# A change to a kernel

A Trainium2 kernel in raw Bass. Each change is traced through the code before it is run; then its result is given, and at the end why.

## The inputs

From the reference program:

~~~python
kernel_name = 'mk_adaln_ffn_d1_seqx_r2_9d275b'
~~~

The reference program's inputs, by name, type and shape:

~~~text
x: float32 [16, 512, 512]
fside_16xSxS_0: float32 [16, 512, 512]
cond_64: float32 [16, 64]
mask_BxS_bk0: bool [16, 512]
L0_cond_g_in: float32 [512]
L0_cond_null_attn_bias: float32 [16]
L0_cond_Wq: float32 [512, 1024]
L0_cond_Wkv: float32 [512, 128]
L0_cond_Wo: float32 [1024, 512]
L0_cond_g_out: float32 [512]
L0_ffn_norm_weight: float32 [512]
L0_ffn_router_weight: float32 [16, 512]
L0_ffn_router_bias: float32 [16]
L0_ffn_fc1_weight: float32 [16, 2048, 512]
L0_ffn_fc1_bias: float32 [16, 2048]
L0_ffn_fc2_weight: float32 [16, 512, 2048]
L0_ffn_fc2_bias: float32 [16, 512]
~~~

## The kernel

This version passes the check below. Parts that the changes do not touch are left out, as marked.

~~~python
from contextlib import ExitStack
import concourse.bass as bass
import concourse.mybir as mybir
from concourse.alu_op_type import AluOpType as ALU
F32 = mybir.dt.float32
F32R = mybir.dt.float32r
BF16 = mybir.dt.bfloat16
I32 = mybir.dt.int32
U32 = mybir.dt.uint32
U8 = mybir.dt.uint8
I16 = mybir.dt.int16
U16 = mybir.dt.uint16
ACT = mybir.ActivationFunctionType
AX_X = mybir.AxisListType.X
P = 128
B, S, D = 16, 512, 512
H, DH = 16, 64
E, F = 16, 2048
N = B * S
NT = N // P
QT = S // P
KD = D // P
KO = H * DH // P
CAP = N // E
CT = CAP // P
# ... lines 26 to 30 left out
MASKED = -1e30
NONE = NT
# ... lines 33 to 35 left out
EP = E + 2
# ... lines 37 to 53 left out
    def __init__(self, eng, sem, base=0):
        self.eng, self.sem, self.base, self.n = eng, sem, base, 0
    def inc(self, instruction):
        instruction.then_inc(self.sem, 1)
        self.n += 1
    def wait(self):
        self.eng.wait_ge(self.sem, self.base + self.n)
# ... lines 61 to 67 left out
def alone(eng, passed):
    eng.sem_inc(passed, 1)
def make_lists(nc, ctx, io, keep):
    with ExitStack() as scope:
        def sb(name, shape, dt=F32):
            return scope.enter_context(nc.sbuf_tensor("lists_" + name, shape, dt))
        def sem(name):
            return ctx.enter_context(nc.semaphore("lists_" + name))
# ... lines 76 to 182 left out
                step.inc(nc.vector.tensor_scalar(keep["unseen"][:, :], seen[:, :], -1.0, 1.0, ALU.mult, ALU.add))
# ... lines 184 to 223 left out
def attend(nc, ctx, io, keep):
    with ExitStack() as scope:
        def sb(name, shape, dt=F32):
            return scope.enter_context(nc.sbuf_tensor("attend_" + name, shape, dt))
        signals = keep["signals"]
        cleared = [s for name in list(ATTEND_SIGNALS)[:CLEARED] for s in signals[name]]
        def sem(name):
            return signals[name][0]
# ... lines 232 to 268 left out
        bank = [scope.enter_context(nc.psum_tensor(f"attend_bank{n}", [P, 512], F32)) for n in range(8)]
# ... lines 270 to 308 left out
        null_in, begun, passed = sem("null_in"), sem("begun"), sem("passed")
        CONSTANTS = 9
        ident, half = keep["ident"], keep["half"]
# ... lines 312 to 330 left out
        with nc.Block() as block:
# ... lines 332 to 843 left out
            def _(pe):
# ... lines 845 to 881 left out
                def products(n, b):
# ... lines 883 to 885 left out
                    for t in range(2):
                        place = slice(DH - t * DH, 3 * DH - t * DH)
                        heads = slice(8 * b + t, 8 * b + 8, 2)
                        last = matmul3(nc, b_pv[b][:, :], (v_hi[:, place], v_lo[:, place]),
# ... lines 890 to 895 left out
                def project(n):
# ... lines 897 to 900 left out
                    for k in range(KO):
                        last = matmul3(nc, b_o[:, :], (oT_hi[:, k, :], oT_lo[:, k, :]),
# ... lines 903 to 906 left out
                def logits(n):
                    done(pe, xnT_copied, n)
                    for k in range(KD):
                        last = nc.tensor.matmul(b_lg[:, 0:E], xnT[:, k, :], keep["router_wT"][:, k, :],
# ... lines 911 to 1068 left out
def route_and_experts(nc, ctx, io, keep):
    HALF = CAP // 2
# ... lines 1071 to 1075 left out
    J = NT // (P // E)
    L = P // E
    W = J * P
    HW = W // 2
    ROUNDS = 16
    HALVES = ROUNDS // 2
    CUT = 384
# ... lines 1083 to 1089 stand in the diff
            return scope.enter_context(nc.sbuf_tensor("experts_" + name, shape, dt))
        def sem(name):
            return ctx.enter_context(nc.semaphore("experts_" + name))
# ... lines 1093 to 1112 left out
        b2 = sb("b2_sb", [P, D])
        pos_a = sb("pos_a", [P, EP, NT], BF16)
        pos_b = sb("pos_b", [P, EP, NT], BF16)
# ... lines 1116 to 1128 stand in the diff
        chosen_sum = sb("chosen_sum", [P, CT])
        none_chosen = sb("none_chosen", [P, CT])
        next_weight = sb("next_weight", [P, CT])
        weight = sb("weight", [P, CT])
        warm = sb("warm", [P, 1])
        rows = sb("rows", [P, CT, D])
        y = sb("y_out", [P, CT, D])
        b_a, b_b, b_c = bank("b_a"), bank("b_b"), bank("b_c")
        b_y = [bank(f"b_y{c}") for c in range(CT)]
        b_turn = bank("b_turn")
# ... lines 1139 to 1160 left out
        base = sb("base", [P, 1])
        found = [sb("found_hi", [P, 1]), sb("found_lo", [P, 1])]
        share = sb("share", [P, 1])
        same_r, same_h, ident_r = [h_lo[:, 0, 0, n * P:(n + 1) * P] for n in range(3)]
        same_i, same, before = p1_copy[:, 0:P].bitcast(I32), p1_copy[:, P:2 * P], p5_copy[:, 0:P]
        tile_id = sb("tile_id", [P, NT])
# ... lines 1167 to 1172 stand in the diff
        val_turned, val_ready, key_ready, low_ready = sem("val_turned"), sem("val_ready"), sem("key_ready"), sem("low_ready")
        iota_ready, same_int, same_ready, before_ready = (
            sem("iota_ready"), sem("same_int"), sem("same_ready"), sem("before_ready"))
        counted_d, counted_a, summed = sem("counted_d"), sem("counted_a"), sem("summed")
        limit_ready, next_limit_ready, met_ready = sem("limit_ready"), sem("next_limit_ready"), sem("met_ready")
        shifted, exp_ready = sem("shifted"), sem("exp_ready")
        gt_ranked, eq_ranked, gt_summed, eq_summed = (
            sem("gt_ranked"), sem("eq_ranked"), sem("gt_summed"), sem("eq_summed"))
# ... lines 1181 to 1187 stand in the diff
        lg_by_row = lg.rearrange("p (j l e) -> p j l e", l=L, e=E)
        high = key.bitcast(I16).rearrange("p (w two) -> p w two", two=2)[:, :, 1]
# ... lines 1190 to 1199 left out
        s_done, w1_hi_done, w1_lo_done = sem("s_done"), sem("w1_hi_done"), sem("w1_lo_done")
# ... lines 1201 to 1205 left out
        hot_step, hot_ready, list_summed, name_ready, list_ready, list_moved = (
            sem("hot_step"), sem("hot_ready"), sem("list_summed"), sem("name_ready"), sem("list_ready"),
            sem("list_moved"))
        meta_in, rows_in, rows_id_ready, next_ready = sem("meta_in"), sem("rows_in"), sem("rows_id_ready"), sem("next_ready")
        ids_ready, weight_ready = sem("ids_ready"), sem("weight_ready")
        x_turned, x_raw_ready, t_ready = sem("x_turned"), sem("x_raw_ready"), sem("t_ready")
        x_hi_ready, x_lo_ready = sem("x_hi_ready"), sem("x_lo_ready")
        passed, x_copied = sem("passed"), sem("x_copied")
        def side_of(tensor, side, blocks):
            return tensor[:, bass.ds(side, 1), blocks, :, :].rearrange("p o b k t -> p (o b k t)")
        with nc.Block() as block:
            @block.sync
            def _(sp):
                def load_w1(chunk, slot):
                    sp.dma_start(w1_raw[:, slot, :, :].rearrange("p b n -> p (b n)"),
                                 io["w1"][bass.ds(chunk, 1), :, :].rearrange("o p n -> p (o n)"))\
                        .then_inc(w1_in[slot], 16)
                def load_w2(chunk, slot):
                    sp.dma_start(w2_raw[:, slot, :], io["w2"][bass.ds(chunk, 1), :, :].rearrange("o p n -> p (o n)"))\
                        .then_inc(w2_in[slot], 16)
                def load_b2(e):
                    sp.wait_ge(y_based, CT + e * CT)
                    sp.dma_start(b2[:, :], io["b2"][bass.ds(e, 1), :].to_broadcast([P, D])).then_inc(b2_in, 16)
                load_w1(0, 0)
                sp.dma_start(b1[:, :, :], io["b1"]).then_inc(b1_in, 16)
                load_w1(1, 1)
                load_w2(0, 0)
                load_w2(1, 1)
                sp.dma_start(io["out"].rearrange("(a n) d -> a (n d)", a=16),
# ... lines 1235 to 1247 stand in the diff
                    for q in range(1, Q + 1):
                        if q == 4:
                            load_b2(e)
                        sp.wait_ge(w1_lo_done, 2 * (e * Q + q + 2))
                        load_w1(e * Q + (q + 3), (q + 1) % 2)
                        sp.wait_ge(w2_lo_done, e * Q + q + 1)
                        load_w2(e * Q + (q + 2), q % 2)
                last = E - 1
                for q in range(1, Q):
# ... lines 1257 to 1259 left out
                    if g + 3 < G:
                        sp.wait_ge(w1_lo_done, 2 * (g + 2))
# ... lines 1262 to 1266 left out
            def _(pool):
                def weight_sums(turn, g, slot):
                    pool.wait_ge(w1_in[slot], (turn + 1) * 16)
                    if not (isinstance(g, int) and g < 2):
                        pool.wait_ge(w1_lo_done, (g - 1) * 2)
                    alone(pool, passed)
# ... lines 1273 to 1276 left out
                    pool.wait_ge(s_done, g * 4 + 1)
                    nc.gpsimd.tensor_tensor(s2, s1, a11, ALU.subtract).then_inc(s_done, 1)
# ... lines 1279 to 1306 stand in the diff
                            .then_inc(first_rows[c] if first else rows_in, 16)
                def keep_ids(n):
                    nc.gpsimd.tensor_copy(next_ids[:, :], ahead[:, TOKEN, :]).then_inc(next_ready, 1)
                def adopt(n):
                    pool.wait_ge(next_ready, 2 * (n + 1))
                    alone(pool, passed)
                    nc.gpsimd.tensor_copy(ids[:, :], next_ids[:, :]).then_inc(ids_ready, 1)
                    nc.gpsimd.tensor_copy(weight[:, :], next_weight[:, :]).then_inc(weight_ready, 1)
                    pool.wait_ge(weight_ready, n + 1)
                    pool.wait_ge(ids_ready, n + 1)
                    alone(pool, passed)
                def add_rows(n):
                    for c in range(CT):
                        pool.wait_ge(y_scaled, n * CT + c + 1)
                        alone(pool, passed)
                        pool.indirect_dma_start(io["out"], bass.IndirectOffsetOnAxis(ids[:, c:c + 1], 0), y[:, c, :],
                                                None, compute_op=ALU.add).then_inc(y_added, 16)
                pool.iota(same_i, [[1, P]], base=P, channel_multiplier=-1).then_inc(same_int, 1)
                pool.memset(zero, 0.0).then_inc(iota_ready, 1)
# ... lines 1326 to 1333 stand in the diff
                          allow_small_or_imprecise_dtypes=True).then_inc(iota_ready, 1)
                pool.iota(ids_b[:, :], [[2, LB]], base=1 - LB, channel_multiplier=0,
                          allow_small_or_imprecise_dtypes=True).then_inc(iota_ready, 1)
                pool.memset(pos_a[:, E:EP, :], -1.0).then_inc(iota_ready, 1)
                pool.memset(pos_b[:, E:EP, :], 0.0).then_inc(iota_ready, 1)
# ... lines 1339 to 1354 stand in the diff
                fetch_meta(0)
                keep_ids(0)
# ... lines 1357 to 1366 stand in the diff
                        if q == 7:
                            move_list(e + 2)
                        elif q == 8:
                            fetch_meta(e + 2)
                    add_rows(e)
# ... lines 1372 to 1377 stand in the diff
                pool.wait_ge(y_added, E * CT * 16)
                pool.wait_ge(meta_in, (E + 1) * CT * 16)
            @block.scalar
            def _(act):
                def split_w1_raw(turn, slot):
                    act.wait_ge(w1_in[slot], (turn + 1) * 16)
                    nc.scalar.activation(w1_hi[:, slot, 0:3, :], w1_raw[:, slot, 1:4, :], ACT.Copy).then_inc(w1_hi_done, 1)
                def split_w1_sums(g, slot):
                    act.wait_ge(s_done, (g + 1) * 4)
                    nc.scalar.activation(w1_hi[:, slot, 3:7, :], s_raw[:, slot, :, :], ACT.Copy)\
                        .then_inc(w1_hi_done, 1)
                def x_copy(n, k, source):
                    first = RAW_B12 if k < 2 else RAW_B22
                    act.wait_ge(x_turned, n * KD + k + 1)
# ... lines 1392 to 1394 left out
                def split_x_raw(n, side):
                    act.wait_ge(x_raw_ready, n * KD)
# ... lines 1397 to 1456 left out
                for a in range(2):
                    act.wait_ge(val_turned, a + 1)
                    nc.scalar.activation(val[:, a * HW:(a + 1) * HW], b_val[a][:, :], ACT.Copy).then_inc(val_ready, 1)
                act.wait_ge(key_ready, 2)
                for n in range(ROUNDS):
                    act.wait_ge(limit_ready, n + 1)
                    for k, cols, out in ((1, slice(0, W), slice(0, W)), (3, slice(CUT, W), slice(W, 2 * W - CUT))):
                        nc.scalar.activation(reached_a[:, out], searched(n)[:, cols], ACT.Sign, bias=limits(n)[:, k:k + 1],
                                             scale=-1.0, accum_out=count_a[:, k:k + 1]).then_inc(counted_a, 1)
                    if n == 1:
                        nc.scalar.activation(low, low_bits, ACT.Copy, scale=UNIT).then_inc(low_ready, 1)
# ... lines 1468 to 1470 left out
                    elif n == 8:
                        split_w1_raw(0, 0)
                    elif n == 9:
                        split_w1_sums(0, 0)
                    elif n == 10:
                        split_w1_raw(0, 1)
                    elif n == 11:
                        split_w1_sums(1, 1)
# ... lines 1479 to 1485 stand in the diff
                adopt_b1(0)
                act.wait_ge(x_turned, 1)
                first_raw(RAW_B11, b_b11[:, :])
                first_split(B11, b_b11[:, :])
                act.wait_ge(x_turned, 2)
                first_split(B21, b_b21[:, :])
                act.wait_ge(x_turned, 3)
                first_raw(RAW_B12, b_b12[:, :])
                act.wait_ge(x_turned, 4)
# ... lines 1495 to 1499 left out
                with act.Fori(0, E - 1) as e:
                    side = act.snap((e + 1) % 2)
                    for q in range(1, Q):
                        middle, end = (), ()
                        if q == 4:
                            middle = (lambda: x_copy(e + 1, 0, b_c),)
                            end = (lambda: x_copy(e + 1, 1, b_turn),)
                        elif q == 5:
                            middle = (lambda: x_copy(e + 1, 2, b_c),)
                            end = (lambda: x_copy(e + 1, 3, b_turn),)
                        elif q == 6:
                            middle = (lambda: split_x_raw(e + 1, side),)
                            end = (lambda: split_x_sums(e + 1, side),)
                        elif q == Q - 1:
                            end = (lambda: adopt_b1(e + 1),)
                        period(e, q, e * Q + q, e * (Q // 2) + q // 2, middle=middle, end=end)
                    period(e + 1, 0, e * Q + Q, e * (Q // 2) + Q // 2,
                           end=tuple(lambda c=c: scale_row(e, c) for c in range(CT)))
# ... lines 1518 to 1523 left out
            def _(dve):
                def split_w1(g, slot, part):
                    dve.wait_ge(w1_hi_done, g * 2 + part + 1)
                    of, source = ((slice(0, 3), w1_raw[:, slot, 1:4, :]), (slice(3, 7), s_raw[:, slot, :, :]))[part]
                    nc.vector.tensor_tensor(w1_lo[:, slot, of, :], source, f32(w1_hi[:, slot, of, :]), ALU.subtract)\
                        .then_inc(w1_lo_done, 1)
                def digit(of, n, tiles, times):
                    return of[:, bass.ds(n, 1), tiles].rearrange("p o t -> p t o")\
                        .to_broadcast([P, tiles.stop - tiles.start, times])
# ... lines 1533 to 1539 stand in the diff
                        nc.vector.tensor_tensor(hot_a[:, :, :], digit(pos_a, n, slice(0, NT), LA),
# ... lines 1541 to 1554 stand in the diff
                    nc.vector.tensor_tensor(hot_b[:, half, :], digit(pos_b, 0, half, LB),
                                            ids_b[:, :].unsqueeze(1).to_broadcast([P, NT // 2, LB]),
                                            ALU.is_equal).then_inc(first_hot, 1)
                    nc.vector.tensor_tensor(hot_a[:, half, :], digit(pos_a, 0, half, LA),
                                            ids_a[:, :].unsqueeze(1).to_broadcast([P, NT // 2, LA]),
                                            ALU.is_equal).then_inc(hot_ready, 1)
                    dve.wait_ge(first_hot, a + 1)
                    nc.vector.tensor_tensor(named[:, half, 0, :], hot_b[:, half, :],
                                            tile_ids[:, half].unsqueeze(2).to_broadcast([P, NT // 2, LB]),
                                            ALU.mult).then_inc(hot_ready, 1)
                def weigh(n):
                    dve.wait_ge(meta_in, (n + 1) * CT * 16)
                    nc.vector.tensor_reduce(chosen_sum[:, :], rows_meta[:, :, :], AX_X, ALU.add).then_inc(weight_step, 1)
                    dve.wait_ge(weight_step, n * 4 + 1)
                    nc.vector.tensor_scalar(none_chosen[:, :], chosen_sum[:, :], 0.0, None, ALU.is_equal).then_inc(weight_step, 1)
                    dve.wait_ge(weight_step, n * 4 + 2)
                    nc.vector.tensor_tensor(chosen_sum[:, :], chosen_sum[:, :], none_chosen[:, :], ALU.add).then_inc(weight_step, 1)
                    dve.wait_ge(weight_step, n * 4 + 3)
                    nc.vector.reciprocal(chosen_sum[:, :], chosen_sum[:, :]).then_inc(weight_step, 1)
                    dve.wait_ge(weight_step, n * 4 + 4)
                    if not (isinstance(n, int) and n == 0):
# ... lines 1576 to 1592 stand in the diff
                                            x_raw[:, RAW_B11:, :, :].rearrange("p b k t -> p (b k t)"),
                                            f32(side_of(x_hi, side, slice(B11, T1))), ALU.subtract).then_inc(x_lo_ready, 1)
                def split_x_sums(n, side):
                    dve.wait_ge(x_hi_ready, (n - 1) * 2 + 2)
                    nc.vector.tensor_tensor(side_of(x_lo, side, slice(T1, T4 + 1)),
                                            y[:, :, :].rearrange("p b n -> p (b n)"),
                                            f32(side_of(x_hi, side, slice(T1, T4 + 1))), ALU.subtract).then_inc(x_lo_ready, 1)
                def x_sum(out, k, left, right):
                    nc.vector.tensor_tensor(y[:, out - T1, k * HALF:(k + 1) * HALF], left, right, ALU.subtract)\
# ... lines 1602 to 1604 left out
                def first_sum(out, left, right):
                    nc.vector.tensor_tensor(y[:, out - T1, :], left, right, ALU.subtract).then_inc(t_ready, 2)
                def first_low(out, source, ready):
                    dve.wait_ge(first_hi, ready)
                    nc.vector.tensor_tensor(side_of(x_lo, 0, slice(out, out + 1)), source,
                                            f32(side_of(x_hi, 0, slice(out, out + 1))), ALU.subtract).then_inc(first_lo, 1)
                def x_first(n, k, source):
                    dve.wait_ge(x_raw_ready, (n - 1) * KD + k + 1)
                    x_sum(T1, k, source[:, 0:HALF], x_raw[:, RAW_B11, k, :])
                def x_others(n, k, source):
                    dve.wait_ge(x_raw_ready, (n - 1) * KD + k + 3)
# ... lines 1616 to 1661 left out
                soft = Count(dve, r_soft)
# ... lines 1663 to 1666 left out
                def shift(a):
                    soft.wait()
# ... lines 1669 to 1671 left out
                def total(a):
                    dve.wait_ge(exp_ready, 1)
                    t = tiles(a, 2)
                    soft.inc(nc.vector.tensor_reduce(row_sum[:, t], gate[:, t, :], AX_X, ALU.add))
                def invert():
                    soft.wait()
                    soft.inc(nc.vector.reciprocal(row_sum[:, :], row_sum[:, :]))
                def normalise(a):
                    soft.wait()
                    t = tiles(a, 4)
# ... lines 1682 to 1698 stand in the diff
                          13: (normalise, 2), 14: (normalise, 3), 15: (shares,)}
                def search(r):
# ... lines 1701 to 1703 left out
                    for k, cols, out in ((2, slice(0, W), slice(0, W)), (3, slice(0, CUT), slice(W, W + CUT))):
                        nc.vector.tensor_scalar(reached_d[:, out], data[:, cols], now[:, k:k + 1], None, ALU.is_ge, ALU.add,
                                                accum_out=count_d[:, k:k + 1]).then_inc(counted_d, 1)
                    if last_hi or last_lo:
                        nc.vector.tensor_scalar(base[:, :], now[:, 0:1], step_of(r) / 2, None, ALU.add).then_inc(next_limit_ready, 1)
                    else:
                        nc.vector.tensor_scalar(next_limit[:, :], ladder[:, :], step_of(r + 1), now[:, 0:1],
                                                ALU.mult, ALU.add).then_inc(next_limit_ready, 1)
# ... lines 1712 to 1770 left out
                nc.vector.scalar_tensor_tensor(flag_g, rank_g, b_gt[:, 0:1], greater, ALU.add, ALU.mult).then_inc(flag_ready, 1)
                dve.wait_ge(eq_summed, 1)
                for a in range(2):
                    cols = slice(a * HW, (a + 1) * HW)
                    nc.vector.scalar_tensor_tensor(flag_e[:, cols], rank_e[:, cols], b_eq[:, 0:1], equal[:, cols],
                                                   ALU.add, ALU.mult).then_inc(flag_ready, 1)
# ... lines 1777 to 1783 left out
                def chosen(a):
                    held = gate[:, tiles(a, 2), :].rearrange("p t e -> p (t e)")
                    nc.vector.scalar_tensor_tensor(held, b_pos[a][:, :], 0.0, held, ALU.is_lt, ALU.mult).then_inc(meta_ready, 1)
                first, others = slice(0, 1), slice(1, E)
                for a in range(2):
                    dve.wait_ge(pos_turned, a + 1)
                    step.inc(places(first, a))
                step.wait()
                soft.wait()
                digits(first)
# ... lines 1794 to 1800 stand in the diff
                    chosen(a)
                split_w1(0, 0, 1)
                step.wait()
                digits(others)
                for part in range(2):
                    split_w1(1, 1, part)
                hot(1, 0)
# ... lines 1808 to 1825 left out
                dve.sem_inc(y_based, CT)
                period(0, 0, ahead=False, end=(lambda: hot(1, 2),))
                def of_expert(e, side):
                    first = isinstance(e, int)
                    for q in range(1, Q):
                        middle, end = (), ()
                        if first and q == 1:
# ... lines 1833 to 1843 stand in the diff
                            end = (lambda: x_first(e + 1, 1, b_turn),)
                            if first:
                                end += (lambda: hot(e + 2, 2), lambda: hot(e + 2, 3))
                        elif q == 5:
                            middle = (lambda: x_others(e + 1, 0, b_c),)
                            end = (lambda: x_others(e + 1, 1, b_turn),)
                        elif q == 6:
                            middle = (lambda: name(e + 2),)
                            end = (lambda: split_x_raw(e + 1, side),)
                        elif q == 7:
                            middle = (lambda: split_x_sums(e + 1, side),)
                            if first:
                                end = (lambda: weigh(1),)
                        period(q, e * Q + q, middle=middle, end=end)
                    period(0, e * Q + Q, middle=(lambda: base_row(e, 0),),
                           end=tuple(lambda c=c: base_row(e, c) for c in range(1, CT)))
# ... lines 1860 to 1862 left out
                for q in range(1, Q):
                    period(q, (E - 1) * Q + q, ahead=q < Q - 1)
                for c in range(CT):
                    base_row(E - 1, c)
            @block.tensor
            def _(pe):
                def make_list(n):
                    first = isinstance(n, int) and n == 0
                    if not first:
                        pe.wait_ge(hot_ready, 4 + n)
                    for t in range(NT):
# ... lines 1874 to 1882 stand in the diff
                def turn(n, k, target):
                    if k == 0:
                        pe.wait_ge(rows_in, n * CT * 16)
                    for i, c in enumerate((2, 3, 0, 1)):
                        last = nc.tensor.transpose(target[:, i * P:(i + 1) * P], rows[:, c, k * P:(k + 1) * P],
                                                   keep["ident"][:, :])
                    last.then_inc(x_turned, 1)
                def product(target, slot, w, side, x, first, last_in):
                    for k in range(2):
                        cols = slice(k * P, (k + 1) * P)
# ... lines 1893 to 1895 left out
                        for i, (left, right) in enumerate(((left_hi, right_hi), (left_hi, right_lo), (left_lo, right_hi))):
                            last = nc.tensor.matmul(target[:, 0:HALF], left, right, start=first and k == 0 and i == 0,
                                                    stop=last_in and k == 1 and i == 2, skip_group_check=True)
                    last.then_inc(product_done, 1)
                def fc2(e, q, f, c):
                    slot = q % 2
                    if f == 0 and q == 0:
                        pe.wait_ge(y_based, e * CT + c + 1)
                    cols = slice(c * P, (c + 1) * P)
                    last = matmul3(nc, b_y[c][:, :], (h_hi[:, slot, f, cols], h_lo[:, slot, f, cols]),
# ... lines 1906 to 1917 left out
                def period(e, q, g, side, rows=None, after_c0=None, after_p4=None, turned=None):
# ... lines 1919 to 1948 left out
                    product(b_a, slot, A22, side, T4, False, True)
# ... lines 1950 to 1954 left out
                        fc2(*rows, 1, 3)
                def turn_next(n, k, g):
# ... lines 1957 to 1963 stand in the diff
                def list_after(n):
                    pe.wait_ge(t_ready, n * 8)
                    make_list(n)
                for j in range(J):
                    if j % 4 == 0:
                        pe.wait_ge(lg_ready, j // 4 + 1)
                    last = nc.tensor.transpose(b_val[j // 4][:, (j % 4) * P:(j % 4 + 1) * P],
                                               lg[:, j * P:(j + 1) * P], keep["ident"][:, :])
                    if j % 4 == 3:
                        last.then_inc(val_turned, 1)
                pe.wait_ge(same_ready, 3)
                for n in range(ROUNDS):
                    pe.wait_ge(counted_a, 2 * (n + 1))
                    nc.tensor.matmul(b_met[:, 0:4], same_h, count_a[:, :], start=True, stop=False)
# ... lines 1978 to 1984 stand in the diff
                nc.tensor.matmul(b_gt[:, 0:1], before, rank_g[:, W - 1:W], start=False, stop=True).then_inc(gt_summed, 1)
                nc.tensor.matmul(b_eq[:, 0:1], same, rank_g[:, W - 1:W], start=False, stop=False)
# ... lines 1987 to 1989 left out
                for j in range(J):
                    nc.tensor.matmul(b_pos[j // 4][:, (j % 4) * P:(j % 4 + 1) * P], flag_g[:, j * P:(j + 1) * P],
                                     ident_r, start=j % 4 == 0, stop=False, skip_group_check=True)
                for j in range(J):
                    if j % 4 == 0:
                        pe.wait_ge(flag_ready, j // 4 + 2)
                    last = nc.tensor.matmul(b_pos[j // 4][:, (j % 4) * P:(j % 4 + 1) * P], flag_e[:, j * P:(j + 1) * P],
                                            ident_r, start=False, stop=j % 4 == 3, skip_group_check=True)
                    if j % 4 == 3:
# ... lines 1999 to 2008 stand in the diff
                        last = nc.tensor.transpose(target[:, at:at + P], rows[:, c, k * P:(k + 1) * P], keep["ident"][:, :])
                        if c % 2 == 1 and k % 2 == 1:
                            last.then_inc(x_turned, 1)
                pe.wait_ge(w1_lo_done, 1)
                pe.wait_ge(first_lo, 1)
                product(b_a, 0, A11, 0, B11, True, False)
                pe.wait_ge(first_lo, 2)
                product(b_c, 0, A12, 0, B21, True, True)
                pe.wait_ge(w1_lo_done, 2)
# ... lines 2018 to 2031 left out
                def of_expert(e, side, next_side):
                    first = isinstance(e, int)
                    for q in range(1, Q):
                        after_c0, after_p4, turned = None, None, None
                        if first and q == 2:
                            after_c0 = lambda: make_list(1)
                        elif q in (4, 5):
                            after_c0 = lambda: turn_next(e + 1, (q - 4) * 2, e * Q + q)
                            if q == 5:
                                turned = lambda: pe.wait_ge(t_ready, (e + 1) * 8 + 1)
                            after_p4 = lambda: turn_next(e + 1, (q - 4) * 2 + 1, e * Q + q)
                        elif q == 6:
                            after_c0 = lambda: list_after(e + 2)
                            turned = lambda: pe.wait_ge(t_ready, (e + 1) * 8 + 5)
                        period(e, q, e * Q + q, side, (e, q - 1), after_c0, after_p4, turned)
                    period(e + 1, 0, e * Q + Q, next_side, (e, Q - 1))
# ... lines 2048 to 2056 left out
def program(nc, io):
    ctx = ExitStack()
    with ctx:
        def sb(name, shape, dt=F32):
            return ctx.enter_context(nc.sbuf_tensor(name, shape, dt))
        keep = {
            "ident": sb("ident", [P, P]),
            "logits": sb("logits", [P, NT + 1, E]),
            "unseen": sb("unseen_tiles", [P, NT]),
            "xn_filled": ctx.enter_context(nc.semaphore("xn_filled")),
            "xn_dram": nc.dram_tensor("xn_dram", [(NT + 1) * P, D], F32).ap(),
            "meta_dram": nc.dram_tensor("meta_dram", [N, E], F32).ap(),
            "weight_dram": nc.dram_tensor("weight_dram", [4 * KO, P], F32).ap(),
            "kl_dram": nc.dram_tensor("kl_dram", [NPAIR, KCOLS], I32).ap(),
# ... lines 2071 to 2134 left out
~~~

## The check

Each version is built for the chip and then run in the instruction-level simulator with its race detector on. The run must end, and the outputs must be finite and agree with the reference within bounds. A version can fail by a data race, a semaphore race, a deadlock, NaN or inf, wrong values, a read of memory that it has not written, or a refusal by the build. The simulator fills memory that was never written with NaN and refuses most reads of bytes that still belong to an earlier tile. The race detector takes semaphore waits and drains, with what follows from them, as order. Queue order serves between TensorE's matmuls and transposes, except in the row-tile case below; on another engine it does not order a compute instruction's write after an earlier compute instruction's read, whatever the distance. It also counts as data races, when nothing orders them, two engines on one PSUM bank and 32-partition quadrant, reads included; two matmuls from different row tiles of one tiling mode into one bank and quadrant; and two Pool instructions in which different Q7 cores both read or both write the same 16 partitions, the cores being counted from each operand's start partition. A wait on an engine's compute instruction covers its earlier compute instructions. Most reads of SBUF or PSUM bytes last written under another tensor's name are refused, padding included.

## Change 1, to the kernel above

~~~diff
--- before.py
+++ after.py
@@ -1083,7 +1083,7 @@
     UNIT = 2.0 ** -16
     LA, LB = 32, CAP // 32
     WHOLE = 1.5 * 2 ** 23
-    SOURCE, WEIGHT, TOKEN = range(3)
+    SOURCE, TOKEN = range(2)
     with ExitStack() as scope:
         scope.enter_context(nc.allow_low_precision(reason="counts are whole numbers up to 1024"))
         def sb(name, shape, dt=F32):
@@ -1116,13 +1116,17 @@
         ids_a = sb("ids_a", [P, LA], BF16)
         ids_b = sb("ids_b", [P, LB], BF16)
         tile_ids = sb("tile_ids", [P, NT], BF16)
-        from_ids = sb("from_ids", [P, NT], BF16)
         part_id = sb("part_id", [P, 1])
         hot_a = sb("hot_a", [P, NT, LA], BF16)
-        named = sb("named", [P, NT, 3, LB], BF16)
-        list_i = sb("list_i", [LA, LB // CT, 3, CT], I32)
+        named = sb("named", [P, NT, 2, LB], BF16)
+        list_i = sb("list_i", [LA, LB // CT, 2, CT], I32)
         name_f = sb("name_f", [LA, LB])
-        ahead = sb("ahead", [P, 3, CT], U32)
+        ahead = sb("ahead", [P, 2, CT], U32)
+        spread_to = sb("spread_to", [LA, LB // CT, P], BF16)
+        first_x = sb("first_x", [LA, 2, LB], BF16)
+        first_part_f = sb("first_part_f", [P, CT])
+        first_all = sb("first_all", [P, CT], I32)
+        name_all = sb("name_all", [LA, LB // CT, CT], I32)
         next_ids = sb("next_ids", [P, CT], U32)
         ids = sb("ids", [P, CT], U32)
         rows_meta = sb("rows_meta", [P, CT, E])
@@ -1167,6 +1171,7 @@
         source = sb("source", [P, NT])
         b_val, b_pos = b_y[0:2], b_y[2:4]
         b_met, b_gt, b_eq = b_a, b_b, b_c
+        b_spread = b_a
         b_b11, b_b21, b_b12, b_b22 = b_y[0], b_y[1], b_b, b_turn
         hot_b = zero.bitcast(BF16)[:, 0:NT * LB].rearrange("p (t b) -> p t b", b=LB)
         lg_ready = sem("lg_ready")
@@ -1181,7 +1186,9 @@
         flag_ready, pos_turned, meta_ready, meta_out = (
             sem("flag_ready"), sem("pos_turned"), sem("meta_ready"), sem("meta_out"))
         r_step, r_soft = sem("r_step"), sem("r_soft")
-        first_hot, first_from, first_part = sem("first_hot"), sem("first_from"), sem("first_part")
+        first_hot, first_part = sem("first_hot"), sem("first_part")
+        spread_ready, first_read, first_spread, first_taken, first_ids_ready = (
+            sem("spread_ready"), sem("first_read"), sem("first_spread"), sem("first_taken"), sem("first_ids_ready"))
         first_raw_ready, first_hi, first_lo, weight_step = sem("first_raw_ready"), sem("first_hi"), sem("first_lo"), sem("weight_step")
         first_rows = [sem(f"first_rows{c}") for c in range(CT)]
         by_row = keep["logits"][:, 0:NT, :].rearrange("p (l j) e -> p j l e", j=J)
@@ -1235,13 +1242,13 @@
                              io["x"].rearrange("(a n) d -> a (n d)", a=16)).then_inc(x_copied, 16)
                 sp.wait_ge(w1_lo_done, 2)
                 load_w1(2, 0)
+                sp.wait_ge(w1_lo_done, 4)
+                load_w1(3, 1)
                 sp.wait_ge(meta_ready, 2)
                 sp.wait_ge(x_turned, KD)
                 for n in range(L):
-                    sp.dma_start(keep["meta_dram"].rearrange("(p t) c -> p t c", t=NT)[:, n * J:(n + 1) * J, :],
+                    sp.dma_start(keep["meta_dram"].rearrange("(l j p) c -> p l j c", l=L, p=P)[:, n, :, :],
                                  gate[:, :, :].rearrange("p (j l) c -> p l j c", l=L)[:, n, :, :]).then_inc(meta_out, 16)
-                sp.wait_ge(w1_lo_done, 4)
-                load_w1(3, 1)
                 sp.wait_ge(w2_lo_done, 1)
                 load_w2(2, 0)
                 with sp.Fori(0, E - 1) as e:
@@ -1279,28 +1286,31 @@
                     pool.wait_ge(s_done, g * 4 + 3)
                     nc.gpsimd.tensor_tensor(s4, a12, s2, ALU.subtract).then_inc(s_done, 1)
                 def move_list(n):
-                    pool.wait_ge(list_ready, 3 * (n + 1))
+                    pool.wait_ge(list_ready, 2 * n)
                     alone(pool, passed)
                     pool.dma_start(ahead[:, :, :].rearrange("p f c -> p (f c)"),
                                    list_i[:, :, :, :].rearrange("a q f c -> a (q f c)").bitcast(U32)).then_inc(list_moved, 16)
                 def fetch_meta(n):
-                    pool.wait_ge(list_moved, (n + 1) * 16)
-                    alone(pool, passed)
                     if isinstance(n, int) and n == 0:
                         pool.wait_ge(meta_out, 16 * L)
+                        pool.wait_ge(first_ids_ready, 2)
                     else:
+                        pool.wait_ge(list_moved, n * 16)
+                        alone(pool, passed)
                         pool.wait_ge(next_ready, 2 * n)
-                        alone(pool, passed)
+                    alone(pool, passed)
                     for c in range(CT):
                         pool.indirect_dma_start(rows_meta[:, c, :], None, keep["meta_dram"],
-                                                bass.IndirectOffsetOnAxis(ahead[:, WEIGHT, c:c + 1], 0)).then_inc(meta_in, 16)
+                                                bass.IndirectOffsetOnAxis(ahead[:, TOKEN, c:c + 1], 0)).then_inc(meta_in, 16)
                 def fetch_rows(n):
-                    pool.wait_ge(list_moved, (n + 1) * 16)
+                    first = isinstance(n, int) and n == 0
+                    if first:
+                        pool.wait_ge(first_ids_ready, 1)
+                    else:
+                        pool.wait_ge(list_moved, n * 16)
+                        alone(pool, passed)
+                        pool.wait_ge(x_turned, n * KD)
                     alone(pool, passed)
-                    first = isinstance(n, int) and n == 0
-                    if not first:
-                        pool.wait_ge(x_turned, n * KD)
-                        alone(pool, passed)
                     for c in range(CT):
                         pool.indirect_dma_start(rows[:, c, :], None, keep["xn_dram"],
                                                 bass.IndirectOffsetOnAxis(ahead[:, SOURCE, c:c + 1], 0))\
@@ -1326,8 +1336,6 @@
                 pool.memset(share[:, :], -(CAP + 1.0) / L).then_inc(iota_ready, 1)
                 pool.iota(tile_id[:, :], [[1, J], [J, L]], base=0, channel_multiplier=0,
                           allow_small_or_imprecise_dtypes=True).then_inc(iota_ready, 1)
-                pool.iota(tile_ids[:, :], [[1, J], [J, L]], base=0, channel_multiplier=0,
-                          allow_small_or_imprecise_dtypes=True).then_inc(iota_ready, 1)
                 pool.iota(part_id[:, :], [[1, 1]], base=0, channel_multiplier=1,
                           allow_small_or_imprecise_dtypes=True).then_inc(iota_ready, 1)
                 pool.iota(ids_a[:, :], [[1, LA]], base=0, channel_multiplier=0,
@@ -1339,16 +1347,12 @@
                 pool.wait_ge(same_ready, 1)
                 pool.affine_select(out=before, in_=same, compare_op=ALU.is_gt, fill=0.0, base=0,
                                    pattern=[[1, P]], channel_multiplier=-1).then_inc(before_ready, 1)
+                pool.memset(spread_to[:, :, :], 1.0).then_inc(spread_ready, 1)
+                pool.wait_ge(spread_ready, 1)
+                pool.affine_select(out=spread_to[:, :, :], in_=spread_to[:, :, :], compare_op=ALU.is_equal, fill=0.0, base=0,
+                                   pattern=[[-1, LB // CT], [1, P]], channel_multiplier=-(LB // CT)).then_inc(spread_ready, 1)
                 weight_sums(0, 0, 0)
                 weight_sums(0, 1, 1)
-                for a in range(2):
-                    half = slice(a * NT // 2, (a + 1) * NT // 2)
-                    pool.wait_ge(first_hot, a + 1)
-                    alone(pool, passed)
-                    nc.gpsimd.tensor_tensor(named[:, half, 1, :], hot_b[:, half, :],
-                                            from_ids[:, half].unsqueeze(2).to_broadcast([P, NT // 2, LB]),
-                                            ALU.mult).then_inc(first_from, 1)
-                move_list(0)
                 fetch_rows(0)
                 weight_sums(1, 2, 0)
                 weight_sums(1, 3, 1)
@@ -1357,10 +1361,12 @@
                 pool.wait_ge(x_copied, 16)
                 weight_sums(2, 4, 0)
                 move_list(1)
-                fetch_meta(1)
-                adopt(0)
-                with pool.Fori(0, E - 1) as e:
+                def of_expert(e):
+                    first = isinstance(e, int)
                     fetch_rows(e + 1)
+                    if first:
+                        fetch_meta(1)
+                        adopt(0)
                     keep_ids(e + 1)
                     for q in range(3, Q + 2):
                         weight_sums(e * (Q // 2) + (q + 2) // 2, e * Q + (q + 2), q % 2)
@@ -1372,6 +1378,9 @@
                     weight_sums(e * (Q // 2) + (Q + 4) // 2, e * Q + (Q + 4), 0)
                     pool.wait_ge(y_added, (e + 1) * CT * 16)
                     adopt(e + 1)
+                of_expert(0)
+                with pool.Fori(1, E - 1) as e:
+                    of_expert(e)
                 for q in range(3, Q - 2):
                     weight_sums((E - 1) * (Q // 2) + (q + 2) // 2, (E - 1) * Q + q + 2, q % 2)
                 add_rows(E - 1)
@@ -1479,7 +1488,7 @@
                 for a in range(2):
                     half = slice(a * NT // 2, (a + 1) * NT // 2)
                     act.wait_ge(first_hot, a + 1)
-                    nc.scalar.activation(named[:, half, 2, :], hot_b[:, half, :], ACT.Copy, scale=part_id[:, 0:1])\
+                    nc.scalar.activation(named[:, half, 1, :], hot_b[:, half, :], ACT.Copy, scale=part_id[:, 0:1])\
                         .then_inc(first_part, 1)
                 act.wait_ge(b1_in, 16)
                 nc.scalar.activation(warm[:, :], b1[:, 0, 0:1], ACT.Gelu).then_inc(passed, 1)
@@ -1533,7 +1542,7 @@
                 def hot(n, part):
                     if part == 0:
                         dve.wait_ge(list_summed, n)
-                        nc.vector.tensor_tensor(named[:, :, 2, :], digit(pos_b, n, slice(0, NT), LB),
+                        nc.vector.tensor_tensor(named[:, :, 1, :], digit(pos_b, n, slice(0, NT), LB),
                                                 ids_b[:, :].unsqueeze(1).to_broadcast([P, NT, LB]),
                                                 ALU.is_equal).then_inc(hot_step, 1)
                     elif part == 1:
@@ -1541,14 +1550,13 @@
                                                 ids_a[:, :].unsqueeze(1).to_broadcast([P, NT, LA]),
                                                 ALU.is_equal).then_inc(hot_step, 1)
                     elif part == 2:
-                        dve.wait_ge(hot_step, (n - 1) * 4 + 1)
-                        for f, numbers in ((0, tile_ids), (1, from_ids)):
-                            nc.vector.tensor_tensor(named[:, :, f, :], named[:, :, 2, :],
-                                                    numbers[:, :].unsqueeze(2).to_broadcast([P, NT, LB]),
-                                                    ALU.mult).then_inc(hot_step, 1)
+                        dve.wait_ge(hot_step, (n - 1) * 3 + 1)
+                        nc.vector.tensor_tensor(named[:, :, 0, :], named[:, :, 1, :],
+                                                tile_ids[:, :].unsqueeze(2).to_broadcast([P, NT, LB]),
+                                                ALU.mult).then_inc(hot_step, 1)
                     else:
-                        dve.wait_ge(hot_step, (n - 1) * 4 + 4)
-                        nc.vector.tensor_scalar(named[:, :, 2, :], named[:, :, 2, :], part_id[:, :], None,
+                        dve.wait_ge(hot_step, (n - 1) * 3 + 3)
+                        nc.vector.tensor_scalar(named[:, :, 1, :], named[:, :, 1, :], part_id[:, :], None,
                                                 ALU.mult).then_inc(hot_ready, 1)
                 def first_list(a):
                     half = slice(a * NT // 2, (a + 1) * NT // 2)
@@ -1576,17 +1584,30 @@
                         dve.wait_ge(weight_ready, n)
                     nc.vector.tensor_tensor(next_weight[:, :], rows_meta[:, :, bass.ds(n, 1)].rearrange("p c o -> p (c o)"),
                                             chosen_sum[:, :], ALU.mult).then_inc(next_ready, 1)
+                def name_first():
+                    dve.wait_ge(list_summed, 1)
+                    nc.vector.tensor_copy(first_x[:, :, :].rearrange("a f b -> a (f b)"), b_turn[0:LA, 0:2 * LB]).then_inc(first_read, 1)
+                    dve.wait_ge(first_spread, 1)
+                    nc.vector.tensor_copy(first_part_f[:, :], b_spread[:, CT:2 * CT]).then_inc(first_taken, 1)
+                    dve.wait_ge(first_taken, 1)
+                    nc.vector.scalar_tensor_tensor(ahead[:, SOURCE, :].bitcast(I32), b_spread[:, 0:CT], float(N), first_part_f[:, :],
+                                                   ALU.min, ALU.add).then_inc(first_ids_ready, 1)
+                    nc.vector.scalar_tensor_tensor(first_all[:, :], b_spread[:, 0:CT], 0.0, first_part_f[:, :],
+                                                   ALU.add, ALU.add).then_inc(first_taken, 1)
+                    dve.wait_ge(first_taken, 2)
+                    nc.vector.tensor_scalar(ahead[:, TOKEN, :].bitcast(I32), first_all[:, :], N - 1, None, ALU.bitwise_and)                        .then_inc(first_ids_ready, 1)
                 def name(n):
                     dve.wait_ge(list_summed, n + 1)
-                    nc.vector.tensor_copy(name_f[:, :], b_turn[0:LA, 2 * LB:3 * LB]).then_inc(name_ready, 1)
-                    dve.wait_ge(name_ready, n + 1)
-                    if not (isinstance(n, int) and n == 0):
-                        dve.wait_ge(list_moved, n * 16)
-                    tile, origin = [b_turn[0:LA, f * LB:(f + 1) * LB].rearrange("a (q c) -> a q c", c=CT) for f in range(2)]
+                    nc.vector.tensor_copy(name_f[:, :], b_turn[0:LA, LB:2 * LB]).then_inc(name_ready, 1)
+                    dve.wait_ge(name_ready, 2 * n - 1)
+                    if not (isinstance(n, int) and n == 1):
+                        dve.wait_ge(list_moved, (n - 1) * 16)
+                    tile = b_turn[0:LA, 0:LB].rearrange("a (q c) -> a q c", c=CT)
                     part = name_f[:, :].rearrange("a (q c) -> a q c", c=CT)
-                    for f, left, by, right in ((SOURCE, origin, P, part), (WEIGHT, part, NT, tile), (TOKEN, tile, P, part)):
-                        nc.vector.scalar_tensor_tensor(list_i[:, :, f, :], left, float(by), right, ALU.mult, ALU.add)\
-                            .then_inc(list_ready, 1)
+                    nc.vector.scalar_tensor_tensor(name_all[:, :, :], tile, 0.0, part, ALU.add, ALU.add).then_inc(name_ready, 1)
+                    nc.vector.scalar_tensor_tensor(list_i[:, :, SOURCE, :], tile, float(N), part, ALU.min, ALU.add)                        .then_inc(list_ready, 1)
+                    dve.wait_ge(name_ready, 2 * n)
+                    nc.vector.tensor_scalar(list_i[:, :, TOKEN, :], name_all[:, :, :], N - 1, None, ALU.bitwise_and)                        .then_inc(list_ready, 1)
                 def split_x_raw(n, side):
                     dve.wait_ge(x_hi_ready, (n - 1) * 2 + 1)
                     nc.vector.tensor_tensor(side_of(x_lo, side, slice(B11, T1)),
@@ -1682,17 +1703,15 @@
                     soft.inc(nc.vector.tensor_tensor(gate[:, t, :], gate[:, t, :], spread(row_sum[:, t], [P, NT // 4, E]),
                                                      ALU.mult))
                 def sources():
-                    dve.wait_ge(iota_ready, 9)
-                    soft.inc(nc.vector.tensor_scalar(source[:, :], tile_id[:, :], -1.0, float(NONE), ALU.mult, ALU.add))
-                    soft.wait()
-                    soft.inc(nc.vector.tensor_tensor(source[:, :].rearrange("p (j l) -> p j l", l=L),
-                                                     source[:, :].rearrange("p (j l) -> p j l", l=L),
-                                                     keep["unseen"][:, :].rearrange("p (l j) -> p j l", j=J), ALU.mult))
+                    dve.wait_ge(iota_ready, 8)
+                    soft.inc(nc.vector.scalar_tensor_tensor(source[:, :].rearrange("p (j l) -> p j l", l=L),
+                                                            keep["unseen"][:, :].rearrange("p (l j) -> p j l", j=J), float(NONE),
+                                                            tile_id[:, :].rearrange("p (j l) -> p j l", l=L), ALU.mult, ALU.add))
                 def from_where():
                     soft.wait()
-                    soft.inc(nc.vector.tensor_tensor(from_ids[:, :], source[:, :], tile_id[:, :], ALU.add))
+                    soft.inc(nc.vector.tensor_scalar(tile_ids[:, :], source[:, :], float(P), None, ALU.mult))
                 def shares():
-                    dve.wait_ge(iota_ready, 9)
+                    dve.wait_ge(iota_ready, 8)
                     soft.inc(nc.vector.tensor_scalar(ids_b[:, :], ids_b[:, :], 1.0 / (2 * LB), None, ALU.mult))
                 beside = {0: (highest, 0), 1: (highest, 1), 2: (shift, 0), 3: (shift, 1), 4: (shift, 2), 5: (shift, 3), 6: (sources,), 7: (from_where,),
                           8: (total, 0), 9: (total, 1), 10: (invert,), 11: (normalise, 0), 12: (normalise, 1),
@@ -1794,7 +1813,7 @@
                 for a in range(2):
                     first_list(a)
                 split_w1(0, 0, 0)
-                name(0)
+                name_first()
                 for a in range(2):
                     step.inc(places(others, a))
                 for a in range(2):
@@ -1833,11 +1852,15 @@
                             middle = (lambda: hot(1, 1),)
                             end = (lambda: hot(1, 3),)
                         elif first and q == 2:
-                            middle = (lambda: weigh(0), lambda: name(1))
-                        elif q == (3 if first else 2):
+                            middle = (lambda: name(1), lambda: weigh(0))
+                        elif first and q == 3:
                             end = (lambda: hot(e + 2, 0), lambda: hot(e + 2, 1))
-                        elif not first and q == 3:
+                        elif q == 1:
+                            end = (lambda: hot(e + 2, 0),)
+                        elif q == 2:
                             middle = (lambda: weigh(e + 1),)
+                            end = (lambda: hot(e + 2, 1),)
+                        elif q == 3:
                             end = (lambda: hot(e + 2, 2), lambda: hot(e + 2, 3))
                         elif q == 4:
                             middle = (lambda: x_first(e + 1, 0, b_c),)
@@ -1874,9 +1897,8 @@
                         if first and t % (NT // 2) == 0:
                             half = t // (NT // 2) + 1
                             pe.wait_ge(hot_ready, 2 * half)
-                            pe.wait_ge(first_from, half)
                             pe.wait_ge(first_part, half)
-                        last = nc.tensor.matmul(b_turn[0:LA, 0:3 * LB], hot_a[:, t, :],
+                        last = nc.tensor.matmul(b_turn[0:LA, 0:2 * LB], hot_a[:, t, :],
                                                 named[:, t, :, :].rearrange("p f b -> p (f b)"),
                                                 start=(t == 0), stop=(t == NT - 1))
                     last.then_inc(list_summed, 1)
@@ -1957,7 +1979,7 @@
                     if k % 2 == 0:
                         pe.wait_ge(sum_done, g * 3 + 1)
                     elif k == 1:
-                        pe.wait_ge(list_ready, 3 * (n + 1))
+                        pe.wait_ge(list_ready, 2 * n)
                     else:
                         pe.wait_ge(t_ready, n * 8 + 2)
                     turn(n, k, b_c if k % 2 == 0 else b_turn)
@@ -1978,7 +2000,7 @@
                     pe.wait_ge(counted_d, 2 * (n + 1))
                     nc.tensor.matmul(b_met[:, 0:4], same_r, count_d[:, :], start=False, stop=True).then_inc(summed, 1)
                 pe.wait_ge(before_ready, 1)
-                pe.wait_ge(iota_ready, 9)
+                pe.wait_ge(iota_ready, 8)
                 nc.tensor.matmul(b_gt[:, 0:1], same, share[:, :], start=True, stop=False)
                 nc.tensor.matmul(b_eq[:, 0:1], same, share[:, :], start=True, stop=False)
                 pe.wait_ge(gt_ranked, 1)
@@ -1999,10 +2021,14 @@
                         last.then_inc(pos_turned, 1)
                 pe.sem_inc(fc2_done, 1)
                 make_list(0)
+                pe.wait_ge(spread_ready, 2)
+                pe.wait_ge(first_read, 1)
+                for n in range(LB // CT):
+                    last = nc.tensor.matmul(b_spread[:, 0:2 * CT], spread_to[:, n, :], first_x[:, :, n * CT:(n + 1) * CT],
+                                            start=n == 0, stop=n == LB // CT - 1)
+                last.then_inc(first_spread, 1)
                 for c in range(CT):
                     pe.wait_ge(first_rows[c], 16)
-                    if c == 2:
-                        pe.wait_ge(list_ready, 3)
                     for k in range(KD):
                         target = ((b_b11, b_b21), (b_b12, b_b22))[c // 2][k // 2]
                         at = (k % 2) * HALF + (c % 2) * P
~~~

### Trace

**Step 1. Hunks in order.**
- `SOURCE, TOKEN = range(2)`: WEIGHT field dropped.
- `named`, `list_i`, `ahead` shrink to 2 fields; `from_ids` goes; new `spread_to`, `first_x`, `first_part_f`, `first_all`, `name_all`.
- `b_spread = b_a`; five new semaphores, `first_from` goes.
- SP: `load_w1(3, 1)` moves ahead of the `meta_dram` stores; `meta_dram` becomes token-ordered.
- Pool: waits of `move_list`, `fetch_meta`, `fetch_rows` renumbered; one iota removed; `spread_to` built; `move_list(0)` removed; expert 0 peeled.
- ACT: `named` field 2 becomes 1.
- DVE: `hot_step` 3 per list; `name_first` new; `name` rewritten; `sources`, `from_where`; `iota_ready` 9 to 8; `hot`/`weigh` schedule.
- PE: list matmul 32 columns; `list_ready` 2n; eight spread matmuls; `list_ready, 3` wait removed.

**Step 2. Constants.** N=8192, NT=64, CAP=512, CT=4, LA=32, LB=16, LB//CT=4 (so four spread matmuls, correcting step 1), L=J=8, KD=4.

**Step 3. Values.** `tile_ids = (unseen*64 + tile_id)*128`. The factor is at most 127, exact in bf16. `first_x` holds such values and parts up to 127, also exact. SOURCE = min(tile, 8192)+part: row 8192+part for unseen tiles, inside `xn_dram` of 8320 rows. TOKEN = (tile+part) & 8191 = tile_id*128+part. `meta_dram "(l j p)"` puts gate slot (j,l) at row (l*8+j)*128+p, and the iota `[[1, J], [J, L]]` gives tile_id = j+8l. Indices agree.

**Step 4. Spread.** The affine value is -n + p - 4a, equal to 0 where p = 4a+n. Matmul n takes `first_x[:, :, 4n:4n+4]`, so out[4a+n, f, c] = list[a, f, 4n+c]. This is the mapping of the DMA from `list_i [a,q,f,c]` to `ahead[p]`. Output `b_a[:, 0:8]`, start on n=0, stop on n=3. The memset is ordered before the in-place select by `pool.wait_ge(spread_ready, 1)`; PE waits 2. Both operands start at partition 0.

**Step 5. Counters.**
- `iota_ready`: the passing total was 9; one iota leaves, total 8, all three waits updated. `tile_ids` is now written by `from_where`; `soft.wait()` before `digits(first)` orders it before `first_list`.
- `hot_step`: parts 0, 1, 2 each add 1. For list 1 the order is 0, 2, 1, 3: part 2 waits 1, part 3 waits 3. For list 2: waits 4 and 6.
- `name_ready`: name(1) copy gives 1, waits 1, `name_all` gives 2, waits 2. name(2): 3, 4.
- `list_ready`: 2n after name(n); `move_list(n)` and `turn_next` k=1 wait 2n.
- `list_moved`: `move_list(1)` gives 16; `fetch_rows(1)` waits 16; name(2) waits 16. Last: e=14 moves list 16, `fetch_meta(16)` waits 256; `meta_in` total 17*64 matches `(E + 1) * CT * 16`.

**Step 6. Can `b_turn` be read by two engines at once in name(n)?** `turn_next` k=1 writes `b_turn` after `list_ready` 2n, the last instruction of name(n), which covers its earlier ones. For the first turns, `b_b22 = b_turn` is written at c=2; the removed wait `list_ready, 3` is replaced by `pe.wait_ge(first_read, 1)` earlier in the PE stream, and the `first_x` copy is the only read. Closed by that wait.

**Step 7. `b_a` bank.** Before the spread, `b_met` readers on DVE precede `first_read`, which PE waits on; any ACT reader lies in omitted lines. After it, DVE reads `b_spread` three times; the third writes `first_all` (`first_taken` 2). `product(b_a, 0, A11, ...)` waits `first_lo` 1, a DVE instruction later than `name_first`, which covers those reads. The turns in between target `b_y[0]`, `b_y[1]`, `b_b`, `b_turn`, none of them `b_a`.

**Step 8. `ahead`, first list.** DVE writes SOURCE (`first_ids_ready` 1); `fetch_rows(0)` waits 1. TOKEN gives 2; `fetch_meta(0)` waits 2; `keep_ids(0)` follows it on the Pool queue. The SOURCE and TOKEN slices are disjoint bytes, 0–15 and 16–31 per partition.

Does `move_list(1)` overwrite `ahead` while it is read? It waits `list_ready` 2, from name(1). Its readers are the `first_rows` gathers, the four `fetch_meta(0)` gathers and `keep_ids(0)`.
- Row gathers: PE waited `first_rows[c]`; `make_list(1)` comes later, name(1) waits `list_summed` 2. Ordered.
- Meta gathers: in the passing code `weigh(0)`, with `dve.wait_ge(meta_in, 64)`, came before name(1), so `list_ready` carried the completion. The diff swaps them: `middle = (lambda: name(1), lambda: weigh(0))`. Now `list_ready` 2 is raised before DVE waits `meta_in`.
- On Pool between `fetch_meta(0)` and `move_list(1)`: `x_copied` 16, then `weight_sums(2, 4, 0)` with `w1_in` and `w1_lo_done` 6 and `s_done`. None names `meta_in`. `w1_lo_done` 6 is split_w1 of g=2, issued in a period near q=0 or 1, ahead of `weigh(0)` at q=2; `w1_in[0]` 48 follows SP waits on `w1_lo_done`, at `2*(q+2)` = 6 for q=1. No path reaches `meta_in`.

The Trainium skill, page "DMA: Bandwidth & Descriptors", states that DMAs on one queue are not ordered and only the completion semaphore orders them. The index read of an indirect gather belongs to that DMA and is signalled only by `meta_in`. So the `move_list(1)` write of `ahead[:, TOKEN, :]` is unordered against the index reads of `fetch_meta(0)`.

**Step 9. Does the passing code contradict this?** There `move_list(e+2)` at q=7 follows `fetch_meta(e+1)` through `weigh(e+1)` (q=3) before name(e+2) (q=6), and `fetch_rows(e+1)` through the turns at q=4, 5. Every such pair was closed by a semaphore chain; the new steady state keeps this (`weigh` at q=2). Only the first pair lost it. For `keep_ids(0)`: `weight_sums` waits `s_done` of a later Pool instruction, which covers the copy.

**Step 10. Other moved Pool work.** `fetch_meta(1)` waits `next_ready` 2 (`keep_ids(0)` and `weigh(0)`), so `rows_meta` is free. `adopt(0)` precedes `keep_ids(1)` and waits `ids_ready`. `weigh(1)` waits `weight_ready` 1. `fetch_rows(1)` waits `x_turned` 4, long met.

**Step 11. Deadlock from SP reorder?** `w1_lo_done` 4 comes from `split_w1(1, 1, ...)`, needing g=1 sums made before `fetch_rows(0)`; no dependence on `meta_out`. `weight_sums(1, 3, 1)` now gets its load earlier. No cycle appears.

**Step 12. Legality.** The new scalar_tensor_tensor ops take at most one PSUM input each and write SBUF. `bitwise_and` has I32 in and out. Added SBUF is about 1.2 KiB against about 2 KiB saved in `named`; the total shrinks. How the builder encodes the immediate `N - 1` is not among the printed lines.

**Step 13. Weighing.** Counts, values and banks close. The open item is the write of `ahead` by `move_list(1)` against the index reads of `fetch_meta(0)`, left without a semaphore chain by the swap of name(1) and `weigh(0)`. The omitted period bodies could not be checked, but the printed waits give no path to `meta_in`. A data race is forecast on that pair.

Verdict before the run: it fails with a data race (chance of passing: 36 in 100).

### Result

The version failed with a data race.

~~~text
RaceCondition: Single-core race (core 0)
WRITE(experts_ahead) without proper synchronization with prior op READ(experts_ahead) that updates experts_meta_in to 16, but this WRITE only waited on experts_meta_in >= 0 since its last clear or decrement (18 increments before that are not counted). The current op is SDMA packets on SWDGE queue 0 (qPoolDynamic) engines 0,1,2,3,4,5,6,7,8,9,10,11,12,13,14,15 (#8 on engine 0).
Prior Instruction I-7562 :  PL DMACopy out=[dt.float32@experts_rows_meta_set:[[64, 128], [1, 16]]] in=[dt.float32@meta_dram_set:[[16, 8192], [1, 16]], dt.uint32@experts_ahead_set+4:[[8, 128], [1, 1]], R[Pool_last_index_7560]] queue=qPoolDynamic mode=Copy oob_is_err=True cce_op=AluOpType.bypass single_packet=False ant_dge_precooked=False  update:S[experts_meta_in]+=16
Current Instruction I-7585 :  PL DMACopy out=[dt.uint32@experts_ahead_set:[[8, 128], [1, 1], [1, 8]]] in=[dt.uint32@experts_list_i_set:[[32, 32], [8, 4], [1, 8]]] queue=qPoolDynamic mode=Copy oob_is_err=True cce_op=AluOpType.bypass single_packet=False ant_dge_precooked=False  update:S[experts_list_moved]+=16
~~~

## Trying a fix

Step 8 found it: prior I-7562 is a `fetch_meta(0)` gather reading TOKEN (`+4`), current I-7585 is `move_list(1)`, with `meta_in` waited only to 0. Step 9 misses `move_list(2)`: `weigh(1)` follows `name(2)`. Waiting for `n * CT * 16` mends both and keeps the swap.

~~~diff
--- before.py
+++ after.py
@@ -1288,4 +1288,5 @@
                 def move_list(n):
                     pool.wait_ge(list_ready, 2 * n)
+                    pool.wait_ge(meta_in, n * CT * 16)
                     alone(pool, passed)
                     pool.dma_start(ahead[:, :, :].rearrange("p f c -> p (f c)"),
~~~

Before `move_list(n)`, exactly n fetches have been issued, so `n * CT * 16` is their full total: 64, then 128, and (e+2)*64 in the loop. Every index read of `ahead` through `meta_in` is then complete. `fetch_meta(1)` waits only for `keep_ids(0)` and `weigh(0)`, neither of which needs `move_list(2)`, so no cycle appears. One wait joins the loop body. The remaining risk is a later fault in the rescheduled experts or left-out periods. Chance of passing: 77 in 100.

The patched version passed the check.

The run confirms that the first race is gone and no other was found, on the simulator and not on a chip. The added wait cures the fault and keeps the swap. It gives up the overlap of `move_list(1)` with `fetch_meta(0)`. For `move_list(2)` the need rests on the printed order, since no run tested that pair alone. From `move_list(3)` on, `weigh(n - 1)` before `name(n)` already gives that order. The try's "`fetch_meta(1)` waits only for `keep_ids(0)` and `weigh(0)`" leaves out its wait for `list_moved` 16. That count comes from `move_list(1)`, whose waits for `list_ready` 2 and `meta_in` 64 do not need `fetch_meta(1)`, so this wait closes no cycle.

## Why change 1 failed

The deciding rule is one of DMA order. Within one ring a later packet's write follows an earlier packet's read, but that does not help here: the index read of an indirect gather belongs to that DMA and is signalled by its completion semaphore. A list move needs the completion of the gathers that read their indices from `ahead`; its place on the Pool queue is not enough.

Before the change, DVE ran `weigh(0)` ahead of `name(1)`, so its wait for `meta_in` 64 stood behind `list_ready` and reached Pool with it. The Trainium skill, "DMA: Bandwidth & Descriptors", states that nothing at all orders DMAs across the 16 engines. Whether a chip would have read changed indices in this case is unsettled.

The trace in hindsight. Step 8 decided it. Its placing of the g=2 split rested on left-out `period` bodies, and the result settles that no path there reached `meta_in`. Its "only the completion semaphore orders them" is too wide: in one ring a later write follows an earlier read, which does not help here.

Step 1, "eight spread matmuls": four, as step 2 corrected.

Step 9, "`weigh(e+1)` (q=3) before name(e+2) (q=6)": false for e=0, where `weigh(1)` stands at q=7, after `name(2)`. "Only the first pair lost it" therefore fails on the printed lines: no printed wait orders `move_list(2)` after `fetch_meta(1)` in the changed version. The patched version's wait for 128 covers that pair.

Step 7 left ACT readers of `b_a` to omitted lines; the patched version passes with them unchanged.

To carry over. When two calls on one engine are swapped, check whether the one moved later held a DMA-completion wait that the other's increment passed on to another engine. For an index buffer rewritten by DMA, find the wait from which each earlier gather's completion follows, peeled first trips included.
